# A change to a kernel

A Trainium2 kernel in raw Bass. Each change is traced through the code before it is run; then its result is given, and at the end why.

## The inputs

From the reference program:

~~~python
kernel_name = 'mk_flamingo_gated_d4_seqx_r8_47ca67'
~~~

The reference program's inputs, by name, type and shape:

~~~text
x: float32 [64, 64, 256]
ctx_2048: float32 [64, 64, 256]
_lenS2: int32 [64]
g_xattn: float32 [4]
g_ffn: float32 [4]
L0_ffn_router_weight: float32 [16, 256]
L0_ffn_router_bias: float32 [16]
L0_ffn_gate_up_proj: float32 [16, 256, 512]
L0_ffn_gate_up_proj_bias: float32 [16, 512]
L0_ffn_down_proj: float32 [16, 256, 256]
L0_ffn_down_proj_bias: float32 [16, 256]
L1_ffn_w_gate_up: float32 [1408, 256]
L1_ffn_w_down: float32 [256, 704]
L1_ffn_norm_weight: float32 [256]
L2_xattn_context_lens: int32 [1]
L2_xattn_Wq: float32 [256, 256]
L2_xattn_bq: float32 [256]
L2_xattn_gq: float32 [256]
L2_xattn_Wk: float32 [256, 256]
L2_xattn_bk: float32 [256]
L2_xattn_gk: float32 [256]
L2_xattn_Wv: float32 [256, 256]
L2_xattn_bv: float32 [256]
L2_xattn_Wk_img: float32 [256, 256]
L2_xattn_bk_img: float32 [256]
L2_xattn_gk_img: float32 [256]
L2_xattn_Wv_img: float32 [256, 256]
L2_xattn_bv_img: float32 [256]
L2_xattn_Wo: float32 [256, 256]
L2_xattn_bo: float32 [256]
L2_ffn_w_router: float32 [256, 128]
L2_ffn_w_gate: float32 [256, 1024]
L2_ffn_w_up: float32 [256, 1024]
L2_ffn_w_down: float32 [128, 256]
L2_ffn_amplitudes: float32 [128, 8, 2]
L2_ffn_expert_scale: float32 [128]
L2_ffn_shared_w_gate: float32 [256, 256]
L2_ffn_shared_w_up: float32 [256, 256]
L2_ffn_shared_w_down: float32 [256, 256]
L3_xattn_w_q: float32 [256, 256]
L3_xattn_b_q: float32 [256]
L3_xattn_w_k: float32 [256, 256]
L3_xattn_b_k: float32 [256]
L3_xattn_w_v: float32 [256, 256]
L3_xattn_b_v: float32 [256]
L3_xattn_w_k_img: float32 [256, 256]
L3_xattn_b_k_img: float32 [256]
L3_xattn_w_v_img: float32 [256, 256]
L3_xattn_b_v_img: float32 [256]
L3_xattn_w_o: float32 [256, 256]
L3_xattn_b_o: float32 [256]
L3_xattn_g_q: float32 [256]
L3_xattn_g_k: float32 [256]
L3_xattn_g_k_img: float32 [256]
L3_ffn_Wg: float32 [256, 8]
L3_ffn_w1: float32 [8, 256, 1024]
L3_ffn_w2: float32 [8, 1024, 256]
~~~

## The kernel

This version passes the check below. Parts that the changes do not touch are left out, as marked.

~~~python
from contextlib import ExitStack
import concourse.bass as bass
from concourse import mybir
F32 = mybir.dt.float32
BF16 = mybir.dt.bfloat16
U32 = mybir.dt.uint32
I32 = mybir.dt.int32
ALU = mybir.AluOpType
ACT = mybir.ActivationFunctionType
AX_X = mybir.AxisListType.X
P = 128
BATCH, SEQ, DIM = 64, 64, 256
TILES = BATCH * SEQ // P
KC = DIM // P
# ... lines 15 to 47 left out
    def __init__(self, eng, sem, step=0, per=0, base=0):
        self.eng, self.sem, self.step, self.per, self.base, self.n = eng, sem, step, per, base, 0
# ... lines 50 to 57 left out
        self.nc, self.ctx, self.sems, self.used = nc, ctx, ExitStack(), []
# ... lines 59 to 68 left out
        self.half = sb(ctx, "half", [P, 64], F32)
    def sb(self, ctx, name, shape, dt, side=None):
        return ctx.enter_context(self.nc.sbuf_tensor(name, shape, dt, side=side))
    def ps(self, ctx, name, shape, dt=F32):
        return ctx.enter_context(self.nc.psum_tensor(name, shape, dt))
    def sem(self, name):
        handle = self.sems.enter_context(self.nc.semaphore(name))
        self.used.append(handle.num)
        return handle
# ... lines 78 to 90 left out
def phase_front(core, x, ctx_tiles, g_xattn, g_ffn, ctxT_dram, q_pieces, k_pieces, n_pieces, pairs, slots):
# ... lines 92 to 99 left out
    gates_loaded, w_loaded, made, tanhed, ones_set = (core.sem("fr_" + k) for k in ("gl", "wl", "mk", "th", "on"))
# ... lines 101 to 109 left out
    with ExitStack() as ctx:
# ... lines 111 to 129 left out
        psS = core.ps(ctx, "fr_psS", [P, 512])
# ... lines 131 to 137 left out
        with nc.Block() as block:
# ... lines 139 to 188 left out
            def _(pool):
# ... lines 190 to 193 left out
                pool.memset(core.half[:, :], -0.5).then_inc(made, 1)
# ... lines 195 to 208 left out
                for g in range(NG):
# ... lines 210 to 214 left out
                    pool.tensor_tensor(core.rstd[:, group(g)], vareps[:, group(g)], core.half[:, 0:G], ALU.pow).then_inc(powed, 1)
# ... lines 216 to 259 left out
            def _(act):
# ... lines 261 to 270 left out
                for g in range(NG):
# ... lines 272 to 288 left out
                    act.activation(nrm[:, :, :, :], psS[:, 0:KC * G * H].rearrange("p (k g h) -> p k g h", k=KC, g=G), ACT.Sqrt).then_inc(rooted, 1)
# ... lines 290 to 378 left out
def phase_norms(core, name):
    nc = core.nc
    stats_done, aggr_done, powed = core.sem(name + "_stats"), core.sem(name + "_aggr"), core.sem(name + "_pow")
    with ExitStack() as ctx:
        stats = core.sb(ctx, name + "_st", [P, TILES, 6], F32)
        vareps = core.sb(ctx, name + "_ve", [P, TILES], F32)
        with nc.Block() as block:
# ... lines 386 to 395 left out
            def _(pool):
                pool.wait_ge(aggr_done, TILES + 1)
                pool.tensor_tensor(core.rstd[:, :], vareps[:, :], core.half[:, 0:TILES], ALU.pow).then_inc(powed, 1)
                pool.wait_ge(powed, 1)
def phase_project(core, name, E, result, weight_rows=None, weight_cols=None, bias=None, yT_all=None, squares=None, prefetch=None):
# ... lines 401 to 497 left out
def phase_topk(core, name, E, K, lg_all, score_all, gate, kind, capacity=None):
    nc = core.nc
    T = TILES
    chain, found, exped, posed, ioted = (core.sem(name + n) for n in ("_ch", "_fd", "_ex", "_ps", "_io"))
    with ExitStack() as ctx:
# ... lines 503 to 513 left out
        if capacity is not None:
            mask = core.sb(ctx, name + "_mask", [P, T, E], F32)
# ... lines 516 to 520 left out
        with nc.Block() as block:
# ... lines 522 to 539 left out
            def _(pe):
                if capacity is not None:
                    pe.wait_ge(posed, 1)
                    pe.wait_ge(ioted, 4)
                    pe.matmul(psR[:, 0:T * E], before[:, :], mask[:, :, :], start=True, stop=True).then_inc(found, 1)
                    pe.matmul(psC[:, 0:T * E], ones[:, :], mask[:, :, :], start=True, stop=True).then_inc(found, 1)
# ... lines 546 to 610 left out
def phase_split(core, name, src, pieces, l2norm):
# ... lines 612 to 619 left out
    made = core.sem(name + "_mk")
    n_store = PIECES
    with ExitStack() as ctx:
# ... lines 623 to 625 left out
        if l2norm:
# ... lines 627 to 631 left out
            psS = core.ps(ctx, name + "_psS", [P, 512])
            psT = core.ps(ctx, name + "_psT", [P, 512])
            psN = core.ps(ctx, name + "_psN", [P, G, DIM])
        with nc.Block() as block:
# ... lines 636 to 688 left out
            def _(act):
# ... lines 690 to 696 left out
                for i in range(-1, NG):
# ... lines 698 to 703 left out
                    if front:
                        act.wait_ge(summed, i + 2)
                        act.activation(nrm[:, :, :, :], psS[:, 0:KC * G * H].rearrange("p (k g h) -> p k g h", k=KC, g=G), ACT.Sqrt).then_inc(rooted, 1)
# ... lines 707 to 783 left out
    def __init__(self, core, ctx, name, q_pieces, k_pieces, early, held_first=2):
        self.core, self.name, self.early, self.held_first = core, name, early, held_first
# ... lines 786 to 789 left out
    def hold(self, ctx, part, slots, side=None):
# ... lines 791 to 794 left out
        tensor, at = self.held[operand][m]
# ... lines 796 to 807 left out
def phase_attend(core, name, slots, ctxT_dram, gate, scale, with_max, beside=None, prelude=None):
# ... lines 809 to 816 left out
    S_BANKS = 3 if with_max else 6
# ... lines 818 to 820 left out
    s_done = [core.sem(f"{n}_sd{b}") for b in range(2)]
# ... lines 822 to 825 left out
    exp_done, pv_done, out_done, gathered, v_laid, made, cleared, gated, inverted, scaled, added, ones_set = (
        core.sem(n + k) for k in ("_ex", "_pv", "_ov", "_ga", "_la", "_mk", "_cl", "_gt", "_iv", "_sc", "_ad", "_on"))
    with ExitStack() as ctx:
# ... lines 829 to 839 left out
        psS = core.ps(ctx, n + "_psS", [P, S_BANKS, 512])
# ... lines 841 to 844 left out
        def at_tile(operand, partitions, t, h, columns=slice(0, DIM)):
# ... lines 846 to 861 left out
        with nc.Block() as block:
# ... lines 863 to 905 left out
            def _(sp):
# ... lines 907 to 930 left out
                for t in range(TILES):
# ... lines 932 to 934 left out
                    if s < NS:
# ... lines 936 to 939 left out
                        elif with_max and t % 2:
# ... lines 941 to 947 left out
            def _(pe):
                def scores(t, h):
                    k = item(t, h)
                    if h == 0 and t % SLOT_TILES == 0:
                        s = t // SLOT_TILES
                        pe.wait_ge(qk_loaded[s % BUFS], 16 * LOADS * (s // BUFS + 1))
                    if k >= 2:
                        pe.wait_ge(ring_read, k - 1)
                    for f in range(2):
                        for b in range(2):
                            ins = pe.matmul(psM[:, k % 2, b, f * DIM:(f + 1) * DIM], at_tile("q", rows(b, ROWS), t, h, slice(f * P, (f + 1) * P)),
                                            at_tile("k", rows(b, ROWS), t, h), start=True, stop=True, tile_position=(HALF * b, 0))
                            if f == 1:
                                ins.then_inc(s_done[b], 1)
                def scores_t(t, h):
                    if h == 0:
                        if with_max:
                            pe.wait_ge(shift_loaded[t % 2], 64 * (t // 2 + 1))
                        elif t % SLOT_TILES == 0:
# ... lines 967 to 971 left out
                    for k in range(KC):
                        for b in range(2):
                            ins = pe.matmul(psS[:, (first + b) % S_BANKS, k * DIM:(k + 1) * DIM], at_tile("k", rows(b, KR), t, h, slice(k * P, (k + 1) * P)),
                                            at_tile("q", rows(b, KR), t, h), start=True, stop=True, tile_position=(HALF * b, 0))
                            if k == KC - 1:
                                ins.then_inc(st_done[b], 1)
                def values(t, part):
                    b, g, k = part // 4, part // 2 % 2, part % 2
                    if part == 0:
# ... lines 981 to 984 left out
                    for q in range(4):
                        ins = pe.matmul(psV[32 * q:32 * q + 2 * V, b, :], vt[:, t % 4, 2 * k + b, g, q, :], pt[:, probs(t, 4 * g + q), b, k, :],
                                        start=(g == 0 and k == 0), stop=(g == 1 and k == KC - 1), tile_position=(0, 32 * q))
# ... lines 988 to 993 left out
                def gather(t, out):
                    pe.wait_ge(out_done, t + 1)
                    for d in range(2):
                        for b in range(2):
                            ins = pe.matmul(out[HALF * b:HALF * b + HALF, d * DIM:(d + 1) * DIM], pick[:, d, :, :, :].rearrange("p g q d -> p (g q d)"),
                                            ov[:, t % 2, b, :], start=True, stop=True, tile_position=(0, HALF * b))
# ... lines 1000 to 1008 left out
                if with_max:
                    for h in range(HEADS):
                        scores(0, h)
                    scores(1, 0)
                    scores(1, 1)
                    turn_and_gather(-1)
                    for h in range(2, HEADS):
                        scores(1, h)
                for t in range(TILES):
                    for h in range(HEADS):
# ... lines 1019 to 1023 left out
                        if t and with_max:
                            for part in ((), (0,), (1,), (2,), (3,), (4,), (5,), (6, 7))[h]:
                                values(t - 1, part)
# ... lines 1027 to 1029 left out
                        if with_max:
                            if t + LEAD < TILES:
                                scores(t + LEAD, h)
                            if h == 1:
                                turn_and_gather(t)
                        elif t and h == 7:
# ... lines 1036 to 1038 left out
                for part in range(HEADS):
                    values(TILES - 1, part)
# ... lines 1041 to 1047 left out
            def _(act):
# ... lines 1049 to 1059 left out
                for t in range(TILES):
                    for h in range(HEADS):
                        if with_max:
                            for b in range(2):
                                act.wait_ge(st_done[b], HEADS * t + h + 1)
                                probs_free(t, h, b)
                                act.activation(pt[:, probs(t, h), b, :, :], psS[:, unit(t, h, b) % S_BANKS, :].rearrange("p (k c) -> p k c", k=KC),
                                               ACT.Exp, scale=scale).then_inc(exp_done, 1)
                        else:
# ... lines 1069 to 1072 left out
                            act.activation(pt[:, probs(t, h), :, :, :], psS[:, first:first + 2, :].rearrange("p b (k c) -> p b k c", k=KC),
# ... lines 1074 to 1079 left out
            def _(dve):
                def maxima(t, h):
                    k = item(t, h)
                    for b in range(2):
                        dve.wait_ge(s_done[b], HEADS * t + h + 1)
# ... lines 1085 to 1147 left out
def phase_turn_weights(core, name, pairs):
# ... lines 1149 to 1151 left out
    with ExitStack() as ctx:
        w = core.sb(ctx, name + "_w", [P, n, KC, DIM], F32)
        wt = core.sb(ctx, name + "_wt", [P, n, KC, DIM], F32)
        ps = core.ps(ctx, name + "_ps", [P, n, 512])
        with nc.Block() as block:
# ... lines 1157 to 1173 left out
            def _(act):
                for m in range(n):
                    act.wait_ge(turned, m + 1)
# ... lines 1177 to 1183 stand in the diff
    KBD = KC * 2 * CJ * SEQ
    VBD = 2 * (CH // 2) * 2 * CV
    def __init__(self, core, ctx, name, room_a, room_b, ctxT_dram, weights, kbd_dram, vbd_dram):
        n = self.name = name
        self.core, self.ctxT, self.weights = core, ctxT_dram, weights
        self.kbd_dram, self.vbd_dram = kbd_dram, vbd_dram
        self.w = room_a[:, 0:4, :].rearrange("p (l k) o -> p l k o", l=2)
        self.b = room_a[:, 4:6, :]
# ... lines 1192 to 1198 stand in the diff
        self.vbd = flat[:, 0:2 * self.VBD].rearrange("p (u c) -> p u c", u=2)
        self.query_gain = flat[:, 3584:4096].rearrange("p (l o) -> p l o", l=2)
        self.gained = core.sem(n + "_gn")
        self.square = flat[:, 3072:3072 + self.ITEMS]
        self.base = flat[:, 3200:3200 + self.ITEMS]
        self.rms = flat[:, 3328:3328 + self.ITEMS]
        self.mask = flat[:, 3456:3456 + CJ]
        self.psK = core.ps(ctx, n + "_psK", [P, 2, 512])
        self.psT = core.ps(ctx, n + "_psT", [P, 2, 512])
        self.made, self.w_loaded, self.projected, self.biased, self.squared, self.based, self.powed = (
            core.sem(n + k) for k in ("_mk", "_wl", "_pj", "_bi", "_sq", "_bs", "_pw"))
# ... lines 1210 to 1227 left out
    def sync(self, sp):
        def store_keys(i):
            u = i % 2
            sp.wait_ge(self.keys_laid, i + 1)
            sp.dma_start(self.kbd_dram[i // TILES][i % TILES], self.kbd[:, u, :]).then_inc(self.k_stored[u], 16)
# ... lines 1233 to 1245 left out
    def gpsimd_setup(self, pool):
        pool.memset(self.vbd, 0.0).then_inc(self.made, 1)
        pool.memset(self.mask, 1.0).then_inc(self.made, 1)
        pool.wait_ge(self.made, 2)
        for u in range(2):
# ... lines 1251 to 1266 stand in the diff
            pool.tensor_tensor(self.rms[:, i:i + 1], self.base[:, i:i + 1], self.core.half[:, 0:1], ALU.pow).then_inc(self.powed, 1)
    def tensor(self, pe):
        def project(i):
            layer, u = i // TILES, i % 2
            pe.wait_ge(self.loaded[i % 4], 16 * (i // 4 + 1))
            if i >= 2:
                pe.wait_ge(self.biased, i - 1)
            for k in range(KC):
                ins = pe.matmul(self.psK[:, u, :], self.ct[:, i % 4, k, :], self.w[:, layer, k, :], start=(k == 0), stop=(k == KC - 1))
            ins.then_inc(self.projected, 1)
# ... lines 1277 to 1285 left out
        for i in range(0, self.ITEMS, 2):
            project(i)
            project(i + 1)
# ... lines 1289 to 1293 left out
    def scalar(self, act):
        def square(i):
            act.wait_ge(self.biased, i + 1)
# ... lines 1297 to 1303 stand in the diff
                square(i)
                square(i + 1)
            if i >= 2:
                act.wait_ge(self.v_stored[u], 16 * (i // 2))
            for b in range(2):
                for hh in range(2):
                    src = self.kv[SEQ * b:SEQ * b + SEQ, i % 4, DIM:2 * DIM].rearrange("p (a h w) -> p a h w", h=2, w=CW)[:, :, hh, :]
                    dst = self.vbd[SEQ * hh:SEQ * hh + SEQ, u, :].rearrange("p (b a h w) -> p b a h w", b=2, h=2, w=CV)
                    ins = act.activation(dst[:, b, :, hh, 0:CW], src, ACT.Copy)
            ins.then_inc(self.values_laid, 1)
# ... lines 1314 to 1320 stand in the diff
        dve.wait_ge(self.projected, i + 1)
        if i >= 4:
            dve.wait_ge(self.values_laid, i - 3)
# ... lines 1324 to 1331 left out
    def lay(self, dve, i):
# ... lines 1333 to 1336 left out
        src = self.psT[:, u, 0:DIM].rearrange("p (x a c) -> p x a c", a=1, c=SEQ).broadcast_to([P, 2 * KC, CJ, SEQ])
        mask = self.mask.rearrange("p (a j b) -> p a j b", a=1, b=1).broadcast_to([P, 2 * KC, CJ, SEQ])
        dve.tensor_tensor(self.kbd[:, u, :].rearrange("p (x j c) -> p x j c", j=CJ, c=SEQ), src, mask, ALU.mult).then_inc(self.keys_laid, 1)
# ... lines 1340 to 1359 left out
def phase_cross(core, name, kbd_dram, vbd_dram, wq, bq, wo, bo, gate, prefetch=None):
    nc = core.nc
    n = name + "_"
    XC = DIM // 2
    NK = 4
    w_loaded, bias_scaled, bias_added = (core.sem(n + k) for k in ("wl", "bs", "ba"))
# ... lines 1366 to 1372 stand in the diff
    k_loaded = [core.sem(f"{n}kl{m}") for m in range(NK)]
    v_loaded = [core.sem(f"{n}vl{m}") for m in range(NK)]
    with ExitStack() as ctx:
        sb, ps = core.sb, core.ps
# ... lines 1377 to 1381 left out
        kbd = sb(ctx, n + "kbd", [P, NK, KC, 2, CJ * SEQ], F32)
        vbd = sb(ctx, n + "vbd", [P, NK, 2, CH // 2, 2 * CV], F32)
# ... lines 1384 to 1386 left out
        base = sb(ctx, n + "base", [P, TILES], F32)
# ... lines 1388 to 1392 left out
        qT = sb(ctx, n + "qT", [P, 3, KC, P], F32)
        prob = sb(ctx, n + "prob", [P, 2, CH, SEQ], F32)
        pT = sb(ctx, n + "pT", [P, 2, CH // 2, P], F32)
        mx = sb(ctx, n + "mx_sb", [P, CH], F32)
        rden = sb(ctx, n + "rden", [P, CH], F32)
        o = sb(ctx, n + "o", [P, 2, DIM], F32)
# ... lines 1399 to 1405 stand in the diff
        heads = psO[:, 0:CH * CV].rearrange("p (h w) -> p h w", w=CV)
        def ok(t):
            return 0 <= t < TILES
        with nc.Block() as block:
            @block.sync
            def _(sp):
# ... lines 1412 to 1416 left out
                def load_values(t):
                    if t >= NK:
                        sp.wait_ge(pv_done, t - NK + 1)
# ... lines 1420 to 1427 stand in the diff
                    if t == 8 and prefetch is not None:
                        prefetch(sp)
                load_values(TILES - 2)
                load_values(TILES - 1)
            @block.gpsimd
            def _(pool):
                pool.memset(ones[:, :], 1.0).then_inc(ones_made, 1)
                for s in range(-6, TILES + 1):
                    t = s + 6
                    if ok(t):
# ... lines 1438 to 1440 left out
                        pool.tensor_tensor(core.rstd[:, t:t + 1], vareps[:, t:t + 1], core.half[:, 0:1], ALU.pow).then_inc(rooted, 1)
# ... lines 1442 to 1448 left out
                    if ok(t):
                        pool.wait_ge(sum_copied, t + 1)
                        pool.tensor_scalar(base[:, t:t + 1], square[:, t:t + 1], CW / DIM, CW * 1e-6, ALU.mult, ALU.add).then_inc(q_based, 1)
                        pool.wait_ge(q_based, t + 1)
                        pool.tensor_tensor(rms[:, t:t + 1], base[:, t:t + 1], core.half[:, 0:1], ALU.pow).then_inc(q_rooted, 1)
# ... lines 1454 to 1460 left out
            def _(pe):
# ... lines 1462 to 1471 left out
                def project(t):
                    u = t % 2
                    if t == 0:
                        pe.wait_ge(w_loaded, 16 * 5)
                    pe.wait_ge(y_copied, t + 1)
                    if t:
                        pe.wait_ge(q_ready, t)
                    if t >= 7:
                        pe.wait_ge(added, t - 6)
                    for c in range(KC):
                        for k in range(KC):
                            ins = pe.matmul(psQ[:, 0, c * P:(c + 1) * P], wqs[:, k, c * P:(c + 1) * P], yT[:, u, k, :], start=(k == 0), stop=(k == KC - 1))
                    ins.then_inc(q_done, 1)
                def sum_squares(t):
# ... lines 1486 to 1488 left out
                    pe.wait_ge(q_added, t + 1)
                    pe.wait_ge(y_copied, min(t + 3, TILES))
# ... lines 1491 to 1510 stand in the diff
                    for r in range(2):
                        if t:
                            pe.wait_ge(p_copied, 2 * (t - 1) + r + 1)
                        for x in range(4):
                            h = CH // 2 * r + 2 * x
                            ins = pe.transpose(psP[:, r, x, :], prob[:, u, h:h + 2, :].rearrange("p h c -> p (h c)"), core.ident[:, :])
                        ins.then_inc(p_turned, 1)
                def values(t):
                    u, m = t % 2, t % NK
                    pe.wait_ge(p_copied, 2 * t + 2)
                    pe.wait_ge(v_loaded[m], 16 * (t // NK + 1))
                    if t:
                        pe.wait_ge(o_ready, t)
# ... lines 1524 to 1530 stand in the diff
                    ins.then_inc(pv_done, 1)
                def turn_out(t):
# ... lines 1533 to 1539 left out
                def project_out(t):
                    u = t % 2
                    pe.wait_ge(o_copied, t + 1)
                    pe.wait_ge(q_ready, min(t + 7, TILES))
                    if t:
                        pe.wait_ge(added, t)
                    for k in range(KC):
                        ins = pe.matmul(psQ[:, 1, :], oT[:, u, k, :], wos[:, k, :], start=(k == 0), stop=(k == KC - 1))
# ... lines 1548 to 1560 stand in the diff
                        sum_squares(s + 2)
                    if ok(s - 2):
                        turn_out(s - 2)
# ... lines 1564 to 1566 left out
            def _(act):
                for s in range(-4, TILES + 3):
# ... lines 1569 to 1582 left out
                    if ok(t):
                        act.wait_ge(shifted, t + 1)
# ... lines 1585 to 1587 left out
                    if ok(t):
                        act.wait_ge(q_ready, t + 1)
                        if t >= 2:
                            act.wait_ge(q_added, t - 1)
                        act.activation(sqT[:, t % 2, :, :], qT[:, t % 3, :, :], ACT.Square).then_inc(q_squared, 1)
# ... lines 1593 to 1603 left out
            def _(dve):
                dve.wait_ge(w_loaded, 16 * 5)
                dve.tensor_scalar(bias_out[:, :], bias_out[:, :], gate, None, ALU.mult).then_inc(bias_scaled, 1)
                for s in range(-6, TILES + 4):
# ... lines 1608 to 1616 left out
                    if ok(s + 6):
                        t = s + 6
                        dve.wait_ge(surveyed, t + 1)
# ... lines 1620 to 1628 stand in the diff
                            dve.wait_ge(p_turned, 2 * (t - 2) + 2)
                        dve.tensor_tensor(prob[:, t % 2, :, :], rows, mx[:, :].rearrange("p (h a) -> p h a", a=1).broadcast_to([P, CH, SEQ]),
                                          ALU.subtract).then_inc(shifted, 1)
                    if ok(s + 3):
# ... lines 1633 to 1640 stand in the diff
                    if ok(s + 5):
                        t = s + 5
                        dve.wait_ge(rooted, t + 1)
# ... lines 1644 to 1647 left out
                    if ok(s - 1):
                        t = s - 1
                        dve.wait_ge(pv_done, t + 1)
                        dve.reciprocal(rden[:, :], heads[:, :, CW]).then_inc(inverted, 1)
# ... lines 1652 to 1654 left out
                        dve.tensor_tensor(o[:, t % 2, :].rearrange("p (h w) -> p h w", w=CW), heads[:, :, 0:CW],
                                          rden[:, :].rearrange("p (h a) -> p h a", a=1).broadcast_to([P, CH, CW]), ALU.mult).then_inc(o_ready, 1)
# ... lines 1657 to 1659 left out
class BitPrelude:
    G = 4
    LAG = 6
    def __init__(self, core, ctx, gate_up, down, norm_weight):
        self.core, self.gate_up_dram, self.down_dram, self.norm_dram = core, gate_up, down, norm_weight
# ... lines 1665 to 1671 left out
        self.part = core.sb(ctx, "bp_part", [P, 2], F32)
# ... lines 1673 to 1682 left out
    def sum_weights(self, dve, m):
# ... lines 1684 to 1686 left out
        dve.tensor_reduce(self.part[:, m:m + 1], w[:, :, :].rearrange("p o i -> p (o i)"), AX_X, ALU.add, apply_absolute_value=True).then_inc(self.summed, 1)
    def root(self, pool, g):
        rows = slice(g * self.G, (g + 1) * self.G)
        var, half = self.core.mv[:, rows, 1], self.core.half[:, 0:self.G]
# ... lines 1691 to 1693 left out
        c.link(pool.tensor_tensor(self.tmp[:, 1, :], self.tmp[:, 0, :], half, ALU.pow))
# ... lines 1695 to 1697 left out
        c.link(pool.tensor_tensor(self.tmp[:, 3, :], self.tmp[:, 2, :], half, ALU.pow))
        c.link(pool.tensor_tensor(self.rr[:, rows], self.tmp[:, 3, :], self.tmp[:, 1, :], ALU.mult))
        c.close()
def phase_bit(core, prelude, gate):
# ... lines 1702 to 1705 left out
    made, total, mu_step, mu_ready, gu_cut, down_cut, cut_step, w_turned, w_copied = (
        core.sem(n + k) for k in ("mk", "to", "ms", "mr", "gc", "dc", "cs", "wt", "wc"))
# ... lines 1708 to 1710 left out
    with ExitStack() as ctx:
        sb, ps = core.sb, core.ps
# ... lines 1713 to 1723 left out
        qT = sb(ctx, n + "qT", [P, 2, G, KC, P], BF16)
# ... lines 1725 to 1744 left out
        def ok(t):
            return 0 <= t < TILES
# ... lines 1747 to 1753 left out
        with nc.Block() as block:
# ... lines 1755 to 1788 left out
            def _(pe):
                pe.wait_ge(made, 2)
                pe.matmul(psD[:, 0:2], ones[:, :], prelude.part[:, :], start=True, stop=True).then_inc(total, 1)
# ... lines 1792 to 1815 left out
                def gate_up(t):
# ... lines 1817 to 1819 left out
                    for b in range(4):
# ... lines 1821 to 1824 left out
                        for k in range(KC):
                            ins = pe.matmul(psG[:, b, 0:HALF], qT[:, t // G % 2, t % G, k, :], guT[:, k, b * HALF:(b + 1) * HALF],
# ... lines 1827 to 1866 left out
            def _(act):
# ... lines 1868 to 1881 left out
                def copy_inputs(g):
# ... lines 1883 to 1885 left out
                    act.activation(qT[:, g % 2, :, :, :], psI[:, :].rearrange("p (j k c) -> p j k c", j=G, k=KC), ACT.Copy).then_inc(i_copied, 1)
# ... lines 1887 to 2007 left out
    K, I = 8, 128
# ... lines 2009 to 2020 left out
def phase_basis_ffn(core, wg, wu, ws, wd, loaded, w_router, amplitudes, expert_scale, gate):
    nc = core.nc
    K, I, E, TOP = 8, 128, 128, 4
# ... lines 2024 to 2029 left out
    g_done, u_done, s_done, g_tanhed, s_tanhed, glued, s_glued, shared, m_turned, m_copied, down_done, added, basised, mixing, mixed = (
        core.sem(n + k) for k in ("g", "u", "s", "gt", "st", "gl", "sg", "sh", "mt", "mc", "d", "a", "bb", "mi", "mx"))
    with ExitStack() as ctx:
        sb, ps = core.sb, core.ps
# ... lines 2034 to 2065 left out
        psS = ps(ctx, n + "psS", [P, 512])
# ... lines 2067 to 2070 left out
        def ok(t):
            return 0 <= t < TILES
        def column(tile, t):
            return tile[:, t:t + 1]
        with nc.Block() as block:
# ... lines 2076 to 2081 left out
            def _(pool):
                pool.iota(iota[:, :], pattern=[[1, E]], base=0, channel_multiplier=0,
                          allow_small_or_imprecise_dtypes=True).then_inc(numbered, 1)
                for t in range(TILES):
# ... lines 2086 to 2088 left out
                    pool.tensor_tensor(column(core.rstd, t), column(vareps, t), core.half[:, 0:1], ALU.pow).then_inc(rooted, 1)
                pool.wait_ge(rooted, TILES)
            @block.tensor
            def _(pe):
# ... lines 2093 to 2135 left out
                def share(t):
# ... lines 2137 to 2140 left out
                    ins.then_inc(s_done, 1)
# ... lines 2142 to 2179 left out
            def _(act):
# ... lines 2181 to 2194 left out
                for s in range(-2, TILES + 1):
# ... lines 2196 to 2218 left out
                    if ok(s):
                        act.wait_ge(s_done, s + 1)
                        if s >= 1:
                            act.wait_ge(shared, s)
                        act.activation(ths[:, :], psS[:, 0:DIM], ACT.Tanh, scale=0.5).then_inc(s_tanhed, 1)
# ... lines 2224 to 2226 left out
            def _(dve):
# ... lines 2228 to 2273 left out
                def shared_rows(t):
                    dve.wait_ge(s_tanhed, t + 1)
                    dve.wait_ge(s_done, t + 1)
                    dve.scalar_tensor_tensor(out=ths[:, :], in0=ths[:, :], scalar=1.0, in1=psS[:, 0:DIM], op0=ALU.add, op1=ALU.mult).then_inc(s_glued, 1)
# ... lines 2278 to 2338 left out
def phase_slots(core, name, E, K, lg_all, weight, slot, gate, capacity=None, expert_of=None):
    nc = core.nc
    T = TILES
# ... lines 2342 to 2344 left out
    with ExitStack() as ctx:
# ... lines 2346 to 2353 left out
        mask = sb(ctx, name + "_mask", [P, T, E], F32)
# ... lines 2355 to 2359 left out
        before = sb(ctx, name + "_before", [P, P], F32)
# ... lines 2361 to 2369 left out
        with nc.Block() as block:
# ... lines 2371 to 2389 left out
            def _(pe):
                pe.wait_ge(posed, 1)
                pe.wait_ge(ioted, 5)
                pe.matmul(psR[:, 0:T * E], before[:, :], mask[:, :, :], start=True, stop=True).then_inc(found, 1)
                pe.matmul(psC[:, 0:T * E], ones[:, :], mask[:, :, :], start=True, stop=True).then_inc(found, 1)
# ... lines 2395 to 2454 left out
def phase_scatter(core, name, K, slot, rows_in, limit, mark, prefetch, pairs=None):
# ... lines 2456 to 2524 left out
def phase_route_scatter(core, w_router, weight, rows_in, limit, mark, gate, prefetch):
# ... lines 2526 to 2534 left out
    with ExitStack() as ctx:
        sb = core.sb
        wr = sb(ctx, n + "wr", [P, KC, E], F32)
        before = sb(ctx, n + "before", [P, P], F32)
# ... lines 2539 to 2553 left out
        mask = sb(ctx, n + "mask", [P, 2, G, E], F32)
# ... lines 2555 to 2567 left out
        with nc.Block() as block:
# ... lines 2569 to 2573 left out
            def _(pool):
# ... lines 2575 to 2586 left out
                def root(h):
                    pool.wait_ge(eased, h + 1)
                    both = slice(2 * h * G, 2 * (h + 1) * G)
                    pool.tensor_tensor(core.rstd[:, both], vareps[:, both], core.half[:, 0:2 * G], ALU.pow).then_inc(rooted, 1)
# ... lines 2591 to 2661 left out
            def _(dve):
# ... lines 2663 to 2681 left out
                def choose(g):
# ... lines 2683 to 2700 left out
                    dve.tensor_tensor(mask[:, v, :, :], hot[:, v, 0, :, :], hot[:, v, 1, :, :], ALU.add).then_inc(masked, 1)
                def carry_on(g):
# ... lines 2703 to 2707 left out
                    for j in range(G):
                        dve.wait_ge(carried, g * (G + 1) + j + 1)
                        dve.tensor_tensor(prefix[:, j + 1, :], prefix[:, j, :], mask[:, g % 2, j, :], ALU.add).then_inc(carried, 1)
# ... lines 2711 to 2746 left out
class TokenRows:
    BATCH = 16
    def __init__(self, core, ctx, name, K, tiles, mark, rows_out):
        self.core, self.K, self.tiles, self.mark, self.rows_out = core, K, tiles, mark, rows_out
# ... lines 2751 to 2753 left out
        self.same = core.sb(ctx, name + "_same", [P, self.BATCH, K], F32)
# ... lines 2755 to 2786 left out
def phase_combine(core, name, K, weight, rows_out, out=None):
# ... lines 2788 to 2792 left out
    with ExitStack() as ctx:
        rows = core.sb(ctx, name + "_rows", [P, BUFS, K, DIM], F32)
        stats = core.sb(ctx, name + "_stats", [P, TILES, 6], F32)
        vareps = core.sb(ctx, name + "_ve", [P, TILES], F32)
        with nc.Block() as block:
# ... lines 2798 to 2833 left out
            if out is None:
                @block.gpsimd
                def _(pool):
                    pool.wait_ge(aggr_done, TILES + 1)
                    pool.tensor_tensor(core.rstd[:, :], vareps[:, :], core.half[:, 0:TILES], ALU.pow).then_inc(powed, 1)
                    pool.wait_ge(powed, 1)
def phase_combine_split(core, name, K, weight, rows_out, q_pieces, slots):
# ... lines 2841 to 2846 left out
    made, weighed, paired, summed, added, stats_done, aggr_done, eps_done, powed = (
        core.sem(name + k) for k in ("_mk", "_wg", "_pa", "_su", "_ad", "_st", "_ag", "_ep", "_pw"))
# ... lines 2849 to 2853 left out
    with ExitStack() as ctx:
        sb = core.sb
        rows = sb(ctx, name + "_rows", [P, BUFS, K, DIM], F32)
# ... lines 2857 to 2865 left out
        psS = core.ps(ctx, name + "_psS", [P, 512])
# ... lines 2867 to 2870 left out
        with nc.Block() as block:
# ... lines 2872 to 2903 left out
            def _(pool):
# ... lines 2905 to 2922 left out
                for i in range(NG):
# ... lines 2924 to 2926 left out
                    pool.tensor_tensor(core.rstd[:, group(i)], vareps[:, group(i)], core.half[:, 0:G], ALU.pow).then_inc(powed, 1)
# ... lines 2928 to 2966 left out
            def _(act):
# ... lines 2968 to 2974 left out
                for i in range(NG + 3):
                    if 0 <= i - 2 < NG:
                        act.wait_ge(head_summed, i - 1)
                        act.activation(nrm[:, :, :, :], psS[:, 0:KC * G * H].rearrange("p (k g h) -> p k g h", k=KC, g=G), ACT.Sqrt).then_inc(rooted, 1)
# ... lines 2979 to 3045 left out
        self.core, self.gate_up, self.gate_up_b, self.down, self.down_b = core, gate_up, gate_up_b, down, down_b
# ... lines 3047 to 3087 left out
        sb, ps = core.sb, core.ps
# ... lines 3089 to 3232 left out
def phase_experts3(core, rows_in, rows_out, w1, w2, w1s, w2s, w_loaded):
    nc = core.nc
    E, F, D = 8, 1024, DIM
    R = 2 * P
# ... lines 3237 to 3243 left out
    with ExitStack() as ctx:
        sb, ps = core.sb, core.ps
# ... lines 3246 to 3257 left out
        with nc.Block() as block:
# ... lines 3259 to 3280 left out
            def _(sp):
# ... lines 3282 to 3291 left out
                def pair(j, last):
# ... lines 3293 to 3305 left out
            def _(pe):
# ... lines 3307 to 3326 left out
                def project(j, g):
                    i, u, m = j * NG + g, g % 2, g // GR
                    pe.wait_ge(relued, j * (NG * 4) + (g * 4 + 4))
                    wait_count(pe, out_ready, j * NG + (g - 1))
                    for tt in range(2):
                        for f in range(FC):
                            ins = pe.matmul(psD[:, u, tt * D:(tt + 1) * D], hT[:, u, f, tt * P:(tt + 1) * P],
                                            w2s[:, m, f, :], start=(f == 0), stop=(f == FC - 1))
                    ins.then_inc(down_done, 1)
                def pair(j, last):
# ... lines 3337 to 3361 left out
def flamingo_decoder(nc, a, out):
# ... lines 3363 to 3368 left out
    kbd = [dram(f"kbd{k}", [TILES, P, KeysValues.KBD]) for k in range(2)]
# ... lines 3370 to 3376 left out
        core = Core(nc, ctx)
# ... lines 3378 to 3458 left out
~~~

## The check

Each version is built for the chip and then run in the instruction-level simulator with its race detector on. The run must end, and the outputs must be finite and agree with the reference within bounds. A version can fail by a data race, a semaphore race, a deadlock, NaN or inf, wrong values, a read of memory that it has not written, or a refusal by the build. The simulator fills memory that was never written with NaN and refuses most reads of bytes that still belong to an earlier tile. The race detector takes semaphore waits and drains, with what follows from them, as order. Queue order serves between TensorE's matmuls and transposes, except in the row-tile case below; on another engine it does not order a compute instruction's write after an earlier compute instruction's read, whatever the distance. It also counts as data races, when nothing orders them, two engines on one PSUM bank and 32-partition quadrant, reads included; two matmuls from different row tiles of one tiling mode into one bank and quadrant; and two Pool instructions in which different Q7 cores both read or both write the same 16 partitions, the cores being counted from each operand's start partition. A wait on an engine's compute instruction covers its earlier compute instructions. Most reads of SBUF or PSUM bytes last written under another tensor's name are refused, padding included.

## Change 1, to the kernel above

~~~diff
--- before.py
+++ after.py
@@ -1177,7 +1177,8 @@
                     act.activation(wt[:, m, :, :], ps[:, m, :].rearrange("p (k o) -> p k o", k=KC), ACT.Copy).then_inc(copied, 1)
 CH = 16
 CW = DIM // CH
-CJ = 4
+CJ = 2
+CR = CJ * CW
 CV = CW + 1
 class KeysValues:
     ITEMS = 2 * TILES
@@ -1192,7 +1193,7 @@
         self.gain = room_a[:, 6, :].rearrange("p (l o) -> p l o", l=2)
         self.kn = room_a[:, 7, :].rearrange("p (u o) -> p u o", u=2)
         self.kv = room_a[:, 8:12, :]
-        self.kbd = room_a[:, 12:16, :].rearrange("p (u x) c -> p u (x c)", u=2)
+        self.kbd = room_a[:, 12:14, :]
         flat = room_b[:, :, :].rearrange("p e c -> p (e c)")
         self.ct = flat[:, 1088:2112].rearrange("p (u k c) -> p u k c", u=4, k=KC)
         self.junk = flat[:, 2112:2112 + DIM]
@@ -1251,16 +1252,16 @@
             v = self.vbd[:, u, :].rearrange("p (x h w) -> p x h w", h=2, w=CV)
             for hh in range(2):
                 pool.memset(v[SEQ * hh:SEQ * hh + SEQ, :, hh, CW], 1.0).then_inc(self.made, 1)
-        for half in range(2):
-            rows = self.mask[SEQ * half:SEQ * half + SEQ, :]
+        for part in range(P // CR):
+            rows = self.mask[CR * part:CR * part + CR, :]
             pool.affine_select(out=rows, in_=rows, compare_op=ALU.is_ge, fill=0.0, base=0,
                                pattern=[[-CW, CJ]], channel_multiplier=1).then_inc(self.made, 1)
-        pool.wait_ge(self.made, 8)
-        for half in range(2):
-            rows = self.mask[SEQ * half:SEQ * half + SEQ, :]
+        pool.wait_ge(self.made, 10)
+        for part in range(P // CR):
+            rows = self.mask[CR * part:CR * part + CR, :]
             pool.affine_select(out=rows, in_=rows, compare_op=ALU.is_ge, fill=0.0, base=CW - 1,
                                pattern=[[CW, CJ]], channel_multiplier=-1).then_inc(self.made, 1)
-        pool.wait_ge(self.made, 10)
+        pool.wait_ge(self.made, 14)
     def gpsimd(self, pool, tile):
         for i in (2 * tile, 2 * tile + 1):
             pool.wait_ge(self.based, i + 1)
@@ -1297,7 +1298,7 @@
             if i:
                 act.wait_ge(self.squared, i)
             act.activation(self.junk, self.kv[:, i % 4, 0:DIM], ACT.Square, accum_out=self.square[:, i:i + 1]).then_inc(self.squared, 1)
-        act.wait_ge(self.made, 10)
+        act.wait_ge(self.made, 14)
         for i in range(self.ITEMS):
             u = i % 2
             if u == 0:
@@ -1314,7 +1315,7 @@
     def vector_setup(self, dve):
         dve.wait_ge(self.w_loaded, 16 * 12)
         dve.tensor_tensor(self.gain, self.gain, self.query_gain, ALU.mult).then_inc(self.gained, 1)
-        dve.wait_ge(self.made, 10)
+        dve.wait_ge(self.made, 14)
         dve.wait_ge(self.gained, 1)
     def bias(self, dve, i):
         layer, u = i // TILES, i % 2
@@ -1366,7 +1367,7 @@
     surveyed, averaged, eased, rooted, y_ready, y_turned, y_copied = (core.sem(n + k) for k in ("sv", "av", "es", "rt", "yr", "yt", "yc"))
     q_done, q_ready, q_squared, q_added, q_summed, sum_copied, q_based, q_rooted, ones_made = (
         core.sem(n + k) for k in ("qd", "qr", "qs", "qa", "qu", "uc", "qb", "qo", "om"))
-    s_done = [core.sem(f"{n}sd{r}") for r in range(2)]
+    s_done = [core.sem(f"{n}sd{g}") for g in range(2 * CJ)]
     maxed, shifted, exped, p_turned, p_copied, pv_done, inverted, o_ready = (
         core.sem(n + k) for k in ("mx", "sf", "ex", "pt", "pc", "pv", "iv", "or"))
     o_turned, o_copied, out_done, added = (core.sem(n + k) for k in ("ot", "oc", "od", "ad"))
@@ -1399,7 +1400,7 @@
         oT = sb(ctx, n + "oT", [P, 2, KC, P], F32)
         psT = ps(ctx, n + "psT", [P, 2, DIM])
         psQ = ps(ctx, n + "psQ", [P, 2, DIM])
-        psS = ps(ctx, n + "psS", [P, 2, KC, CJ * SEQ])
+        psS = ps(ctx, n + "psS", [P, 2, KC, 2, CJ * SEQ])
         psP = ps(ctx, n + "psP", [P, 2, 4, P])
         psO = ps(ctx, n + "psO", [P, 512])
         psU = ps(ctx, n + "psU", [P, 512])
@@ -1420,8 +1421,8 @@
                     sp.dma_start(vbd[:, t % NK, :, :, :].rearrange("p b a c -> p (b a c)"), vbd_dram[t]).then_inc(v_loaded[t % NK], 16)
                 for t in range(TILES):
                     if t >= NK:
-                        for r in range(2):
-                            sp.wait_ge(s_done[r], t - NK + 1)
+                        for g in range(2 * CJ):
+                            sp.wait_ge(s_done[g], t - NK + 1)
                     sp.dma_start(kbd[:, t % NK, :, :, :].rearrange("p k b c -> p (k b c)"), kbd_dram[t]).then_inc(k_loaded[t % NK], 16)
                     if t >= 2:
                         load_values(t - 2)
@@ -1491,20 +1492,22 @@
                     if t:
                         pe.wait_ge(sum_copied, t)
                     pe.matmul(psT[:, 1, 0:1], sqsum[:, u, :], ones[:, :], start=True, stop=True).then_inc(q_summed, 1)
-                def scores(t):
+                def scores(t, j):
                     u, m = t % 3, t % NK
-                    pe.wait_ge(q_ready, t + 1)
-                    pe.wait_ge(k_loaded[m], 16 * (t // NK + 1))
-                    if t:
-                        pe.wait_ge(shifted, t)
+                    if j == 0:
+                        pe.wait_ge(q_ready, t + 1)
+                        pe.wait_ge(k_loaded[m], 16 * (t // NK + 1))
+                        if t:
+                            pe.wait_ge(shifted, t)
                     for k in range(KC):
                         for b in range(2):
                             for r in range(2):
-                                rows = slice(SEQ * r, SEQ * r + SEQ)
-                                ins = pe.matmul(psS[SEQ * b:SEQ * b + SEQ, r, k, :], qT[rows, u, k, SEQ * b:SEQ * b + SEQ],
-                                                kbd[rows, m, k, b, :], start=True, stop=True, tile_position=(SEQ * r, SEQ * b))
+                                g = 2 * j + r
+                                rows = slice(CR * g, CR * g + CR)
+                                ins = pe.matmul(psS[SEQ * b:SEQ * b + SEQ, r, k, j, :], qT[rows, u, k, SEQ * b:SEQ * b + SEQ],
+                                                kbd[rows, m, k, b, :], start=True, stop=True, tile_position=(CR * g, SEQ * b))
                                 if k == KC - 1 and b == 1:
-                                    ins.then_inc(s_done[r], 1)
+                                    ins.then_inc(s_done[g], 1)
                 def turn_probs(t):
                     u = t % 2
                     pe.wait_ge(exped, t + 1)
@@ -1524,7 +1527,7 @@
                     for r in range(2):
                         for k in range(KC):
                             for j in range(2):
-                                pair = 4 * k + 2 * r + j
+                                pair = 4 * k + 2 * j + r
                                 for b in range(2):
                                     ins = pe.matmul(psO[SEQ * b:SEQ * b + SEQ, 2 * CV * pair:2 * CV * (pair + 1)], pT[:, u, 4 * r + 2 * k + j, SEQ * b:SEQ * b + SEQ],
                                                     vbd[:, m, b, pair, :], start=True, stop=True, tile_position=(0, SEQ * b))
@@ -1548,13 +1551,15 @@
                     ins.then_inc(out_done, 1)
                 for s in range(-4, TILES + 3):
                     if ok(s + 1):
-                        scores(s + 1)
+                        scores(s + 1, 0)
                     if ok(s + 4):
                         turn_y(s + 4)
+                    if ok(s + 3):
+                        project(s + 3)
+                    if ok(s + 1):
+                        scores(s + 1, 1)
                     if ok(s):
                         turn_probs(s)
-                    if ok(s + 3):
-                        project(s + 3)
                     if ok(s - 1):
                         values(s - 1)
                     if ok(s + 2):
@@ -1620,9 +1625,9 @@
                         dve.bn_aggr(core.mv[:, t, :], stats[:, t % 2, :]).then_inc(averaged, 1)
                     if ok(s + 1):
                         t = s + 1
-                        for r in range(2):
-                            dve.wait_ge(s_done[r], t + 1)
-                        rows = psS[:, :, :, :].rearrange("p r k (j c) -> p (r k j) c", c=SEQ)
+                        for g in range(2 * CJ):
+                            dve.wait_ge(s_done[g], t + 1)
+                        rows = psS[:, :, :, :, :].rearrange("p r k j (h c) -> p (r k j h) c", c=SEQ)
                         dve.tensor_reduce(mx[:, :], rows, AX_X, ALU.max).then_inc(maxed, 1)
                         dve.wait_ge(maxed, t + 1)
                         if t >= 2:
@@ -1633,8 +1638,8 @@
                         t = s + 3
                         dve.wait_ge(q_done, t + 1)
                         if t >= 3:
-                            for r in range(2):
-                                dve.wait_ge(s_done[r], t - 2)
+                            for g in range(2 * CJ):
+                                dve.wait_ge(s_done[g], t - 2)
                             dve.wait_ge(q_squared, t - 2)
                         dve.tensor_tensor(qT[:, t % 3, :, :], psQ[:, 0, :].rearrange("p (k c) -> p k c", k=KC),
                                           bias_q[:, :].rearrange("p (k a) -> p k a", a=1).broadcast_to([P, KC, P]), ALU.add).then_inc(q_ready, 1)
~~~

### Trace

1. Hunks in order.
- `CJ` 4→2, new `CR = 32`; `KBD = KC*2*CJ*SEQ` falls from 1024 to 512.
- `self.kbd` becomes `room_a[:, 12:14, :]`.
- Mask built in 4 parts of 32 partitions; `made` waits become 10 and 14.
- ACT and DVE wait for `made` 14.
- `s_done` grows to 4 semaphores.
- `psS` becomes [P, 2, KC, 2, 128].
- SP waits on four `s_done` before reloading `kbd`.
- `scores(t, j)`: 32-row tiles at `CR*g`, output `psS[.., r, k, j, :]`, waits only at `j == 0`.
- `pair = 4k + 2j + r` in `values`.
- PE order: `scores(s+1,0)`, `turn_y`, `project`, `scores(s+1,1)`, `turn_probs`.
- DVE: four waits, new view of `psS`; four waits before rewriting `qT`.

2. `self.kbd` shape. Old: `(u x) c -> u (x c)` over 4 rows gave 2c = 1024, so c = 512. New: two rows of 512, so `kbd[:, u, :]` is 512 = KBD. `lay` writes `(x j c)` with x = 4, j = 2, c = 64 = 512, matching `src` broadcast to [P, 4, 2, 64]. The SBUF `kbd` slot is KC·2·128 = 512 too. Shapes agree.

3. `made` counts. Two memsets (2), four ones-memsets (6), four selects (10), wait 10, four selects (14), wait 14. Pool, ACT and DVE all use 14, the full total. The wait at 10 lies after all ten increments are issued and before any more, so only one set meets it.

4. Do the Pool selects race? Cores count from each operand's start, so core 0 handles partitions 0-15, 32-47, 64-79, 96-111 in the four instructions: disjoint partitions. The mask memset is ordered by `pool.wait_ge(self.made, 2)`, the two passes by wait 10. Starts 0, 32, 64, 96 with 32 partitions are whole quadrants.

5. Mask values, with p the channel inside the part (the old code used base 0 for both halves, so p is relative). First select keeps p − 16j ≥ 0; second keeps 15 + 16j − p ≥ 0. So mask[p, j] = 1 for 16j ≤ p ≤ 16j+15, p in 0..31, j in 0..1. Each 32-row group holds two heads, one per column block.

6. PSUM banks of `psS`. Bytes: 2·2·2·128·4 = 4096, as before; r selects a 2 KiB bank, with k at 256 columns and j at 128 inside it. Writers: j=0 uses g=0 (rows 0-31) to bank r=0 and g=1 (rows 32-63) to bank r=1. j=1 uses g=2 (rows 64-95) to bank 0 and g=3 (rows 96-127) to bank 1. Both b values are written, so all four quadrants. Inside one call each row tile has its own bank. Across calls, row tiles 0 and 64 share bank 0, and 32 and 96 share bank 1, all in the same 32×64 tiling mode. Question: what orders g=0 before g=2?

7. The pair `scores(t,0)` → `scores(t,1)`. The Trainium skill, "PSUM — Partial Sum Buffer", states that different row tiles must not write one bank at once and that software has to synchronise them. The check does not accept queue order across row tiles. `scores(t,1)` has no wait of its own, since all waits sit under `if j == 0`. An order must come from a wait in `turn_y(s+4)` or `project(s+3)` that follows from completion of `scores(s+1,0)`.
- `project(s+3)` waits `y_copied ≥ s+4`: the copy of `turn_y(s+3)`, issued in trip s−1, before `scores(s+1,0)`.
- `q_ready ≥ s+3`: the DVE add for tile s+2, in DVE trip s−1, after `s_done ≥ s` (tile s−1 scores) only.
- `added ≥ s−3`: an old tile.
- The body of `turn_y` is left out. Its waits stand before its own transposes. The first printed DVE wait covering tile s+1 scores is on all four `s_done` at s+2, and SP waits on all four likewise. A PE wait depending on those would include g=2,3 and deadlock. Any wait on `y_turned` for `turn_y(s+4)` would have to come from `project(s+3)`, which waits one tile lower.

8. Last trips, where no unseen line takes part. At s = 28, `ok(32)` is false, so `turn_y` is skipped; only `project(31)` lies between `scores(29,0)` and `scores(29,1)`, with waits `y_copied 32`, `q_ready 31`, `added 25`, all covering earlier work. At s = 29 and s = 30 both `ok(s+4)` and `ok(s+3)` are false: `scores(30,0)` is followed directly by `scores(30,1)`. The matmul g=0, k=1, b=1 into bank 0, partitions 64-127, is followed two instructions later or soon after by g=2 into bank 0: its k=0, b=1 matmul writes the same quadrants. No semaphore wait or drain lies between them. This is the listed data race: two matmuls from different row tiles of one mode into one bank and quadrant. At s = −1 the same pair occurs for tile 0 with only full-array matmuls between, which carry no semaphore on the scores.

9. Reverse pair, `scores(t,1)` → `scores(t+1,0)`: `pe.wait_ge(shifted, t)` follows from DVE waiting all four `s_done`, so it is ordered. That same wait also protects the later `j == 1` writes against the DVE reads of the previous tile.

10. Head order. Dim 128k + 32g + 16h gives head 8k + 2g + h = 8k + 4j + 2r + h. The DVE view `(r k j h)` gives slot 8r + 4k + 2j + h. `turn_probs` takes slots 8r + 2x, +1 with x = 2k + j, landing at `pT` index 4r + 2k + j. True pair = head/2 = 4k + 2j + r, matching the new `pair`. For r=1, k=0, j=1: g=3, heads 6 and 7, pair 3. Each matmul has `start=True, stop=True`, so cleared bits harm nothing.

11. Deadlock from the reorder? `project(s+3)` now precedes `scores(s+1,1)`. It needs the q add of DVE trip s−1, preceded by `s_done ≥ s+1` (tile s, finished in PE trip s−1) and, among the printed waits, `q_done ≥ s+3`, `q_squared ≥ s`, `p_turned` for tile s−2 and `pv_done` of earlier trips. None needs tile s+1 scores. `s_done[g]` rises once per tile, matching waits t+1, t−2 and t−NK+1.

12. Build. Tile position (96, 64b) matches operand start 96 and output start 64b; the Trainium skill, "TensorE: Matmul & The Clock Gate", lists 0/32/64/96 as the positions. Two extra semaphores are added; the total cannot be formed from the printed lines. SBUF use falls.

13. Weighing. Shapes, counts, mask and head order hold. The fault is step 7-8: row tiles 0/64 and 32/96 share a PSUM bank with only interleaved instructions between them, and with nothing at all for tiles 30 and 31. It is present on every schedule. A build refusal over the row tile at 96 is a lesser possibility that would come earlier. The forecast is a data race on `psS`.

Verdict before the run: it fails with a data race (chance of passing: 12 in 100).

### Result

The version failed with a data race.

~~~text
RaceCondition: Serialization hazard (Pool instruction with Q7 core 2 writing SBUF partitions 32-47 then Pool instruction with Q7 core 0 writing SBUF partitions 32-47): the earlier instruction is Pool instruction #176 and engine Pool is only synchronized with Pool instructions through #173 when the current instruction issues; two Q7 cores both reading, or both writing, the same 16 SBUF partitions at the same time can corrupt data and hang the Pool engine (seen on trn2 hardware). Make the Pool engine wait for the earlier instruction's completion before it issues the current one.
Earlier instruction:
I-10298 :  PL Memset out=[dt.float32@e0_bd_set+560:[[4096, 64], [34, 16]]] mode=Const constant=1065353216  update:S[kv_mk]++1
Current instruction:
I-10301 :  PL TensorScalarAffineSelect out=[dt.float32@e0_bd_set+134528:[[4096, 32], [1, 2]]] in=[R[Pool_zero], dt.float32@e0_bd_set+134528:[[4096, 32], [1, 2]]] base=0 pattern=[[-16, 2]] channel_multiplier=1 compare_op=AluOpType.is_ge fill_value=nan  update:S[kv_mk]++1
~~~

## Trying a fix

Step 4 compares only the selects with one another. Earlier instruction #176, offset 560, is the ones-memset for u = 1, hh = 0: 64 partitions from 0, so core 2 writes 32-47. The current select, offset 134528 = 32 * 4096 + 3456, is part 1 of `self.mask`: it starts at partition 32, so core 0 writes 32-47. `wait_ge(self.made, 2)` covers only through #173. The old selects began at 0 and 64, as the memsets do; `CR * part` moved the cores. Pool must wait for all six increments before the first select; one wait also covers part 3. Separately, steps 7 and 8 hold: `scores(t, 1)` needs an order after `scores(t, 0)`, here waits for `s_done[0]` and `s_done[1]` at t + 1, since row tiles 0/64 and 32/96 share banks.

~~~diff
--- before.py
+++ after.py
@@ -1253,4 +1253,5 @@
             for hh in range(2):
                 pool.memset(v[SEQ * hh:SEQ * hh + SEQ, :, hh, CW], 1.0).then_inc(self.made, 1)
+        pool.wait_ge(self.made, 6)
         for part in range(P // CR):
             rows = self.mask[CR * part:CR * part + CR, :]
@@ -1500,4 +1501,7 @@
                         if t:
                             pe.wait_ge(shifted, t)
+                    else:
+                        for r in range(2):
+                            pe.wait_ge(s_done[r], t + 1)
                     for k in range(KC):
                         for b in range(2):
~~~

Two memsets and four ones-memsets make exactly 6, all issued before the new wait, so every select follows them. Each `s_done[r]` for r in 0, 1 reaches t + 1 in `scores(t, 0)`, earlier on PE, so the second wait cannot deadlock and orders the shared banks. No semaphore or space is added. A remaining risk is left-out lines around the moved `project`; it looks smaller than the two faults closed. Chance of passing: 82 in 100.

The patched version passed the check.

The run confirms that both waits together let the version pass; neither was tested alone, so the need for the `psS` wait rests on the code, and the patched version was not run on a chip. "Steps 7 and 8 hold" goes too far: step 7's "tile s−1 scores) only" is false. "Before the first select" is also stricter than the rule: part 0 keeps the memsets' cores, so a covering wait between the selects of parts 0 and 1 would have served. The patch cures the fault, giving up overlap of selects with ones-memsets and of a tile's two `scores` calls.

## Why change 1 failed

The rule comes from the message and the check: two Pool instructions in which different Q7 cores both read, or both write, the same 16 partitions need a wait or an explicit drain between them, even when their bytes differ. The message reports possible corruption and a hang seen on trn2. Before the change no such wait was needed there, because the shared start partitions gave each group of 16 the same core in memset and select.

The trace in hindsight. The forecast of a data race came true by another cause. Steps 7-8 decided it with the `psS` row-tile conflict, which follows from the code but was not reported by a run.

Step 4 compared the selects with each other and, against the "only" of the fix, with the mask memset; it skipped the four ones-memsets.

Step 13, "The fault is step 7-8", is false for the reported failure.

Step 7, "after `s_done ≥ s` (tile s−1 scores) only", is false: DVE trip s−1 first waits for `s_done ≥ s+1`, tile s, as step 11 has it. The conflict stands all the same, since that wait does not cover tile s+1.

Step 7, and step 8 at s = −1, rested partly on the left-out `turn_y`; step 5 inferred relative channels. The build accepted row tile 96, and the patched version supports mask and head order in the simulator.

To carry over. When a change alters the start partition of a Pool instruction, work out which Q7 core serves each 16 partitions, counted from the operand's start. Compare that with every Pool instruction, before or after it, that no covering wait separates from it, including those on other bytes. A wait or an explicit drain is needed where different cores both read, or both write, the same 16 partitions.
